# A change to a kernel

A Trainium2 kernel in Tile for eight cores. Each change is traced through the code before it is run; then its result is given, and at the end why.

## The inputs

From the reference program:

~~~python
kernel_name = 'mk_adaln_d2_jaxref_r8_0b6299'
~~~

The reference program's inputs, by name, type and shape, before any split over the cores:

~~~text
L0_attn_x: bfloat16 [2, 1024, 256]
L0_attn_Wq: bfloat16 [256, 256]
L0_attn_bq: bfloat16 [256]
L0_attn_Wk: bfloat16 [256, 256]
L0_attn_bk: bfloat16 [256]
L0_attn_Wv: bfloat16 [256, 256]
L0_attn_bv: bfloat16 [256]
L0_attn_Wo: bfloat16 [256, 256]
L0_attn_bo: bfloat16 [256]
L0_ffn_Wg: bfloat16 [256, 8]
L0_ffn_w1: bfloat16 [8, 256, 896]
L0_ffn_w3: bfloat16 [8, 256, 896]
L0_ffn_w2: bfloat16 [8, 896, 256]
L0_c: bfloat16 [2, 256]
L0_wmod: bfloat16 [256, 1536]
L1_attn_Wq: bfloat16 [256, 256]
L1_attn_Wk: bfloat16 [256, 256]
L1_attn_Wv: bfloat16 [256, 256]
L1_attn_Wo: bfloat16 [256, 256]
L1_attn_gamma: bfloat16 [16]
L1_attn_beta: bfloat16 [16]
L1_ffn_gate_w: bfloat16 [4, 16, 256]
L1_ffn_expert_w: bfloat16 [4, 16, 256, 256]
L1_c: bfloat16 [2, 256]
L1_wmod: bfloat16 [256, 1536]
~~~

## The kernel

This version passes the check below. Parts that the changes do not touch are left out, as marked.

~~~python
from contextlib import ExitStack
import numpy as np
from concourse import mybir
from concourse.kernels.custom_comms.mesh import tile_mesh_alltoall_device, tile_mesh_allgather_device
GRP = [list(range(8))]
ALL = ("core_a", "core_b", "hbm")
f32, f16, bf, i32 = mybir.dt.float32, mybir.dt.float16, mybir.dt.bfloat16, mybir.dt.int32
AF = mybir.ActivationFunctionType
OP = mybir.AluOpType
AX = mybir.AxisListType
CAP = 96
def input_shard_spec():
    hd = (("core_b", "hbm"), None)
    return {
        "L0_attn_x": (None, ALL, None),
        "L0_attn_Wq": hd, "L0_attn_Wk": hd, "L0_attn_Wv": hd,
        "L0_attn_bq": (("core_b", "hbm"),), "L0_attn_bk": (("core_b", "hbm"),),
        "L1_attn_Wq": hd, "L1_attn_Wk": hd, "L1_attn_Wv": hd,
        "L1_ffn_expert_w": (None, ALL, None, None),
    }
def _consts():
    c = {}
    sel = np.zeros((128, 192))
    pc = np.zeros((128, 128))
    for h in range(4):
        for j in range(16):
            r = 16 * h + j
            sel[r, 32 * h + j] = 1
            for jj in range(16):
                pc[r, 32 * h + jj] = (1.0 if j == jj else 0.0) - 1.0 / 16
        for i in range(8):
            e, o = 16 * h + 2 * i, 16 * h + 2 * i + 1
            sel[o, 32 * h + 16 + 2 * i] = -1
            sel[e, 32 * h + 16 + 2 * i + 1] = 1
    sel[0:64, 128:192] = np.eye(64)
    fold = np.zeros((128, 128))
    for h in range(4):
        for j in range(16):
            for a in (0, 16):
                for b in (0, 16):
                    fold[32 * h + a + j, 32 * h + b + j] = 1
    blk = np.zeros((128, 4))
    rep = np.zeros((128, 64))
    for h in range(4):
        blk[32 * h:32 * h + 16, h] = 1 / 16
        for j in range(16):
            rep[j, 16 * h + j] = 1
    inv = 1.0 / 10000.0 ** (np.arange(8) / 8)
    fr = inv[:, None] * np.arange(1024)[None]
    cs = np.tile(np.concatenate([np.repeat(np.cos(fr), 2, 0), np.repeat(np.sin(fr), 2, 0)]), (4, 1))
    eye = np.eye(128)
    c["early"] = [("idh", eye, f16), ("sel", sel, bf), ("fold", fold, f16)]
    c["rope"] = [("rope", cs, f16)]
    c["late"] = [("idb", eye, bf), ("tri", np.triu(np.ones((128, 128))), bf), ("pc", pc, f16), ("rep", rep, bf), ("blk", blk, f16),
                 ("ut", np.concatenate([np.triu(np.ones((128, 128)), 1), np.ones((128, 128))], 1), f16),
                 ("iota", np.tile(np.arange(CAP)[None] - 2000.0, (128, 1)), f16), ("idf", eye, f32)]
    return c
def kernel(tc, ins, outs):
    nc = tc.nc
    V, A, T, G, S = nc.vector, nc.scalar, nc.tensor, nc.gpsimd, nc.sync
    ET = mybir.EngineType
    with tc.sbuf_pool(name="cp", bufs=1) as cp, tc.sbuf_pool(name="wp", bufs=2) as wp, \
            tc.manual_schedule(engines={ET.PE, ET.Activation, ET.DVE}):
        _body(tc, ins, outs, cp, wp)
def _body(tc, ins, outs, cp, wp):
    nc = tc.nc
    V, A, T, G, S = nc.vector, nc.scalar, nc.tensor, nc.gpsimd, nc.sync
    def sb(shape, dt, name, **kw):
        return cp.tile(shape, dt, name=name, **kw)
    def after(dma, inst):
        tc.add_manual_dep(dma.ins, inst.ins.name, mybir.DependencyInfo(mybir.DependencyClass.Sync, mybir.DependencyReason.DATA), reason="pace the loads")
    cons = {}
    CON = _consts()
    def load_consts(eng, group):
        parts = []
        for n, a, dt in CON[group]:
            parts.append(np.ascontiguousarray(np.asarray(a).astype(mybir.dt.np(dt))).view(np.uint16))
        a = np.ascontiguousarray(np.concatenate(parts, 1))
        t = sb([128, a.shape[1]], bf, "c_" + group, tag="c_" + group)
        d = nc.inline_tensor(a.view(mybir.dt.np(bf)), name="k_" + group)
        r = eng.dma_start(out=t[:], in_=d[:, :])
        o = 0
        for (n, _, dt), p in zip(CON[group], parts):
            w = p.shape[1]
            cons[n] = t[:, o:o + w].bitcast(dt) if dt != bf else t[:, o:o + w]
# ... lines 86 to 91 left out
        A.dma_start(out=c4[:, 0, :, b], in_=ins["L0_c"][b, :].rearrange("(k p) -> p k", p=128))
# ... lines 93 to 97 left out
        G.dma_start(out=c4[:, 1, :, b], in_=ins["L1_c"][b, :].rearrange("(k p) -> p k", p=128))
# ... lines 99 to 103 left out
        G.dma_start(out=bqk[:, i:i + 1], in_=ins["L0_attn_b" + n][:].unsqueeze(1))
# ... lines 105 to 115 left out
    onesh = sb([128, 128], f16, "onesh")
# ... lines 117 to 123 left out
    V0 = sb([128, 8, 4, 17], f16, "V0")
# ... lines 125 to 129 left out
    def late_loads():
        r = [S.dma_start(out=ewr[:], in_=ins["L1_ffn_expert_w"][:, :, :, :].rearrange("l e (h o) d -> o l e h d", h=2)),
             S.dma_start(out=wmod[:, 1], in_=ins["L1_wmod"][:, :].rearrange("(k p) n -> p k n", p=128)),
             S.dma_start(out=wo[:, 1], in_=ins["L1_attn_Wo"][:, :].rearrange("(k p) n -> p k n", p=128)),
             S.dma_start(out=gwr[:], in_=ins["L1_ffn_gate_w"][:, :, :].rearrange("l e d -> e l d")),
             S.dma_start(out=wgb[:], in_=ins["L0_ffn_Wg"][:, :].rearrange("(k p) n -> p k n", p=128)),
             S.dma_start(out=gbt0[:, 0:1], in_=ins["L1_attn_gamma"][:].unsqueeze(1)),
             S.dma_start(out=gbt0[:, 1:2], in_=ins["L1_attn_beta"][:].unsqueeze(1))]
        for i, n in enumerate("qkv"):
            r.append(S.dma_start(out=qkv[1][:, i], in_=ins["L1_attn_W" + n][:, :]))
        return r
    w1, w3, w2 = [], [], []
    moe_srcs = []
    def alloc_moe(hf):
        t1_ = sb([128, 4, 2, 896], bf, "w1_%d" % hf, tag="s1_%d" % hf)
        t3_ = sb([128, 4, 2, 896], bf, "w3_%d" % hf, tag="s3_%d" % hf)
        t2_ = sb([128, 4, 7, 256], bf, "w2_%d" % hf, tag="s2_%d" % hf)
        for i in range(4):
            w1.append(t1_[:, i])
            w3.append(t3_[:, i])
            w2.append(t2_[:, i])
    def load_moe(j):
        e = j // 3
        if j % 12 == 0:
            alloc_moe(j // 12)
        dst, n = ((w1, "w1"), (w3, "w3"), (w2, "w2"))[j % 3]
        return S.dma_start(out=dst[e], in_=ins["L0_ffn_" + n][e, :, :].rearrange("(k p) n -> p k n", p=128))
    def sqrt_preload():
        A.activation(tiny[:, 1:2], tiny[:, 0:1], AF.Sqrt)
    def exp_preload():
        A.activation(tiny[:, 1:2], tiny[:, 0:1], AF.Exp)
    def ln_stats(xt):
        st = wp.tile([128, 2, 6], f32, name="st", tag="st")
        mv = wp.tile([128, 2, 2], f32, name="mv", tag="mv")
        for b in range(2):
            V.bn_stats(st[:, b, :], xt[:, b, :])
        for b in range(2):
            V.bn_aggr(mv[:, b, :], st[:, b, :])
        r = wp.tile([128, 2], f32, name="rs", tag="rs")
        A.activation(r[:], mv[:, :, 1], AF.Sqrt, bias=eps[:])
        return mv, r
    cur = {}
    npool = [0]
    def phase(nbig, nsm):
        if "st" in cur:
            cur["st"].close()
        st = ExitStack()
        npool[0] += 1
        if nbig:
            cur["b"] = st.enter_context(tc.psum_pool(name="pb%d" % npool[0], bufs=nbig))
        cur["s"] = st.enter_context(tc.psum_pool(name="ps%d" % npool[0], bufs=nsm))
        cur["st"] = st
    def big(name):
        return cur["b"].tile([128, 2, 512], f32, name=name, tag="big")
    def sm(name, dt=f32):
        return cur["s"].tile([128, 512 if dt == f32 else 1024], dt, name=name, tag="sm")
    phase(1, 6)
    if True:
        c8 = c4[:].rearrange("p l k b -> p (l k b)")
        e4 = sb([128, 8], f32, "e4")
        sTf = sT_ = sb([128, 2, 2, 2], f16, "sT")
        def silu_c(l):
            o = slice(4 * l, 4 * l + 4)
            V.tensor_scalar(e4[:, o], e4[:, o], 1.0, None, OP.add)
            V.reciprocal(e4[:, o], e4[:, o])
            V.tensor_tensor(sT_[:].rearrange("p l k b -> p (l k b)")[:, o], c8[:, o], e4[:, o], OP.mult)
        exp_preload()
        A.activation(e4[:, 0:4], c8[:, 0:4], AF.Exp, scale=-1.0)
        sqrt_preload()
        st = wp.tile([128, 2, 6], f32, name="st", tag="st")
        mv = wp.tile([128, 2, 2], f32, name="mv", tag="mv")
# ... lines 201 to 206 left out
        r0 = wp.tile([128, 2], f32, name="rs", tag="rs")
        A.activation(r0[:], mv[:, :, 1], AF.Sqrt, bias=eps[:])
        exp_preload()
        A.activation(e4[:, 4:8], c8[:, 4:8], AF.Exp, scale=-1.0)
        xn0 = sb([128, 2, 256], f16, "xn0")
        V.reciprocal(r0[:], r0[:])
        for b in range(2):
            V.tensor_scalar(xn0[:, b, :], x[:, b, :], mv[:, b, 0:1], r0[:, b:b + 1], OP.subtract, OP.mult)
        modT = sb([128, 2, 6, 2, 2], f32, "modT")
        pm_ = {}
        def mod_mm(l, mods):
            pm = sm("pm%d" % l)
            for m in mods:
                for ch in range(2):
                    for k in range(2):
                        T.matmul(pm[:, (m * 2 + ch) * 2:(m * 2 + ch) * 2 + 2], lhsT=wmod[:, l, k, m * 256 + ch * 128:m * 256 + ch * 128 + 128],
                                 rhs=sT[:, l, k, :], start=(k == 0), stop=(k == 1))
            pm_[l, mods[0]] = pm
        def mod_fin(l, mods):
# ... lines 226 to 228 left out
            for m in mods:
                if m in (1, 4):
                    V.tensor_scalar(modT[:, l, m], modT[:, l, m], 1.0, None, OP.add)
                if m in (2, 5):
                    u = wp.tile([128, 4], f32, name="u", tag="gu")
                    g2 = wp.tile([128, 4], f32, name="g2", tag="gg")
# ... lines 235 to 240 left out
        def bc_diag(l, m):
            d = wp.tile([128, 2, 2, 128], f16, name="dg", tag="dg", bufs=2)
            for b in range(2):
                for ch in range(2):
                    V.tensor_scalar(d[:, b, ch, :], cons["idh"], modT[:, l, m, ch, b:b + 1], None, OP.mult)
            dgs[l, m] = d
        def bc_mm(l, m):
            pm = sm("pbc")
            T.matmul(pm[:], lhsT=onesh[:], rhs=dgs[l, m][:].rearrange("p b c f -> p (b c f)"), start=True, stop=True)
            pm_["bc", l, m] = pm
        def bc_fin(l, m, out):
            V.tensor_copy(out[:], pm_["bc", l, m][:].rearrange("p (b d) -> p b d", b=2))
        def send_h(l, xn):
            hs = wp.tile([128, 8, 2, 128], f16, name="hs", tag="hs", bufs=1)
            h1 = wp.tile([128, 2, 2, 128], f16, name="h1", tag="h1", bufs=1)
# ... lines 256 to 268 left out
            hT = wp.tile([128, 8, 2, 128], f16, name="hT", tag="hT", bufs=1)
# ... lines 270 to 273 left out
        hT = send_h(0, xn0)
        WT0 = sb([128, 2, 320], bf, "WT0")
        pw = big("pw0")
        sel = cons["sel"]
        for k in range(2):
            ks = slice(128 * k, 128 * k + 128)
            for i in range(2):
                T.matmul(pw[:, k, 128 * i:128 * i + 128], lhsT=qkv[0][:, i, ks], rhs=sel[0:64, 0:128], start=True, stop=True)
            T.matmul(pw[:, k, 256:320], lhsT=qkv[0][:, 2, ks], rhs=sel[0:64, 128:192], start=True, stop=True)
        V.tensor_copy(WT0[:, 0], pw[:, 0, 0:320])
        A.copy(WT0[:, 1], pw[:, 1, 0:320])
        pbias = sm("pbias")
        T.matmul(pbias[:, 0:2], lhsT=sel[0:64, 0:128], rhs=bqk[:], start=True, stop=True)
        bias = sb([128, 4], f32, "bias")
        V.tensor_copy(bias[:, 0:2], pbias[:, 0:2])
        mod_mm(0, [2, 3, 4, 5])
        mod_fin(0, [2, 3, 4, 5])
        silu_c(1)
        WoT = [sb([128, 2, 256], bf, "WoT%d" % l) for l in range(2)]
        def wo_mm(l):
            pt = sm("ptw", bf)
            for k in range(2):
                for oh in range(2):
                    T.transpose(pt[:, k * 256 + oh * 128:k * 256 + oh * 128 + 128], wo[:, l, oh, 128 * k:128 * k + 128], cons["idb"])
            pm_["wo", l] = pt
        def wo_fin(l):
            V.tensor_copy(WoT[l][:], pm_["wo", l][:, 0:512].rearrange("p (k o) -> p k o", k=2))
        Osb = sb([128, 8, 4, 16], f16, "Osb")
        Oall = sb([128, 8, 64], f16, "Oall")
        iters = []
        def attention(l, QT, KT, Vt, dq, bg):
            pend = []
            del iters[:]
            def pv(item):
                P, i, qc, hp, q0, Ops = item
                for hh in range(2):
                    h = 2 * hp + hh
                    for j in range(q0 // 128, 4):
                        T.matmul(Ops[:, (j * 4 + h) * 17:(j * 4 + h) * 17 + 17], lhsT=P[:, hh, j * 128 - q0:j * 128 - q0 + 128],
                                 rhs=Vt[:, i, h, :], start=False, stop=(i == 4 * qc + j), skip_group_check=True)
                if i == 4 * qc + 3 and hp == 1:
                    o3 = Ops[:, 0:272].rearrange("p (n c) -> p n c", c=17)
                    rc = wp.tile([128, 16], f32, name="rc", tag="rc")
                    if dq is None:
                        V.reciprocal(rc[:], o3[:, :, 16])
                    else:
                        V.tensor_tensor(rc[:], o3[:, :, 16], dq[:, 16 * qc:16 * qc + 16], OP.add)
                        V.reciprocal(rc[:], rc[:])
                    V.tensor_tensor(Osb[:, 4 * qc:4 * qc + 4].rearrange("p j h c -> p (j h) c"), o3[:, :, 0:16],
                                    rc[:].unsqueeze(2).to_broadcast([128, 16, 16]), OP.mult)
            n = 0
            for qc in range(2):
                Ops = sm("Ops")
                T.matmul(Ops[:, 0:272], lhsT=zrow[:, 0:128], rhs=zrow[:, 0:272], start=True, stop=True, skip_group_check=True)
                for i in range(4 * qc + 4):
                    q0 = max(0, i - 4 * qc) * 128
                    w = 512 - q0
                    Sts = []
                    for hp in range(2):
                        St = big("St")
                        Sts.append(St)
                        for hh in range(2):
                            h = 2 * hp + hh
                            T.matmul(St[:, hh, 0:w], lhsT=KT[32 * h:32 * h + 32, 128 * i:128 * i + 128],
                                     rhs=QT[32 * h:32 * h + 32, 512 * qc + q0:512 * qc + 512], start=True, stop=True)
                    for hp in range(2):
                        St = Sts[hp]
                        P = wp.tile([128, 2, 512], bf, name="P", tag="P", bufs=4)
                        if l == 0:
                            iters.append(A.activation(P[:, :, 0:w], St[:, :, 0:w], AF.Exp, scale=0.25))
                        elif i < 4 * qc and n % 3 == 2:
                            sq = wp.tile([128, 2, 512], bf, name="sq", tag="hs", bufs=1)
                            V.tensor_copy(sq[:], St[:])
                            V.tensor_tensor(P[:], sq[:], sq[:], OP.mult)
                        else:
                            iters.append(A.activation(P[:, :, 0:w], St[:, :, 0:w], AF.Square))
                        if i >= 4 * qc:
                            V.tensor_tensor(P[:, :, 0:128], P[:, :, 0:128], cons["tri"].unsqueeze(1).to_broadcast([128, 2, 128]), OP.mult)
                        pend.append((P, i, qc, hp, q0, Ops))
                        for f in bg.get(n, ()):
                            f()
                        n += 1
                    while len(pend) > 2:
                        pv(pend.pop(0))
            while pend:
                pv(pend.pop(0))
        def out_proj(l, WoG, res, xo):
            pts = [sm("pto", f16), sm("pto", f16)]
            for b in range(2):
                for k in range(2):
                    T.transpose(pts[b][:, k * 128:(k + 1) * 128],
                                Oall[:, 4 * b + 2 * k:4 * b + 2 * k + 2, :], cons["idh"])
            OT = wp.tile([128, 4, 128], f16, name="OT", tag="OT", bufs=1)
            V.tensor_copy(OT[:, 0:2], pts[0][:, 0:256].rearrange("p (n t) -> p n t", n=2))
            A.copy(OT[:, 2:4], pts[1][:, 0:256].rearrange("p (n t) -> p n t", n=2))
            pos_ = [sm("po"), sm("po")]
            for b in range(2):
                for k in range(2):
                    T.matmul(pos_[b][:, 0:256], lhsT=OT[:, 2 * b + k, :], rhs=WoG[:, b, k, :], start=(k == 0), stop=(k == 1))
            for b in range(2):
                V.tensor_tensor(xo[:, b, :], pos_[b][:, 0:256], res[:, b, :], OP.add)
        rope = cons["rope"]
        QT = sb([128, 1024], f16, "QT", tag="QT")
        KT = sb([128, 1024], f16, "KT", tag="KT")
        def proj_T(hT, WT, c0, c, out):
            for k in range(2):
                T.matmul(out, lhsT=WT[:, k, c0:c0 + 128], rhs=hT[:, 4 * c:4 * c + 4, k, :], start=(k == 0), stop=(k == 1))
        def proj_V(hT, WT, c0, name):
            pv_ = sm(name)
            for i in range(8):
                for k in range(2):
                    T.matmul(pv_[:, 64 * i:64 * i + 64], lhsT=hT[:, i, k, :], rhs=WT[:, k, c0:c0 + 64], start=(k == 0), stop=(k == 1))
            return pv_
        kst = [None, None]
        def qk_a(c):
            cs = slice(512 * c, 512 * c + 512)
            pk = sm("pk")
            proj_T(hT, WT0, 128, c, pk[:])
            pq = sm("pq")
            proj_T(hT, WT0, 0, c, pq[:])
            kst[c] = wp.tile([128, 512], f16, name="kst", tag="kst", bufs=2)
            V.scalar_tensor_tensor(kst[c][:], pk[:], bias[:, 1:2], rope[:, cs], OP.add, OP.mult)
            V.scalar_tensor_tensor(QT[:, cs], pq[:], bias[:, 0:1], rope[:, cs], OP.add, OP.mult)
        def qk_b(c, eng):
            cs = slice(512 * c, 512 * c + 512)
            pf = sm("pf")
            T.matmul(pf[:], lhsT=cons["fold"], rhs=kst[c][:], start=True, stop=True)
            if eng is A:
                A.copy(KT[:, cs], pf[:])
            else:
                V.tensor_copy(KT[:, cs], pf[:])
        bc_diag(0, 2)
        qk_a(0)
        pv0 = proj_V(hT, WT0, 256, "pv0")
        qk_b(0, A)
        V.tensor_copy(V0[:, :, :, 0:16], pv0[:].rearrange("p (i h c) -> p i h c", i=8, h=4))
        bc = {k: sb([128, 2, 256], f32, "bc_" + k) for k in ("sb0", "cb0", "gb0", "gb1")}
        ga = {}
        WoG = [sb([128, 2, 2, 256], f16, "WoG%d" % l) for l in range(2)]
        xres = sb([128, 2, 256], f32, "xres")
        def ga_tile(l):
            ga[l] = sb([128, 2, 256], f32, "ga%d" % l, tag="ga")
            return ga[l]
        def wog(l):
            for b in range(2):
                G.tensor_tensor(WoG[l][:, b], WoT[l][:], ga[l][:, b, :].unsqueeze(1).to_broadcast([128, 2, 256]), OP.mult)
        def xres_mm():
            pr = sm("pr")
            for k in range(2):
                T.matmul(pr[:, 0:256], lhsT=bvc[:, k:k + 1].to_broadcast([128, 128]), rhs=WoT[0][:, k, :], start=(k == 0), stop=(k == 1))
            pm_["xr"] = pr
        def xres_fin():
            tb = wp.tile([128, 256], f32, name="tb", tag="tb", bufs=1)
            V.tensor_tensor(tb[:], pm_["xr"][:, 0:256], bob[:], OP.add)
            G.tensor_tensor(xres[:], ga[0][:], tb[:].unsqueeze(1).to_broadcast([128, 2, 256]), OP.mult)
            G.tensor_tensor(xres[:], xres[:], x[:], OP.add)
        wsend = [sb([128, 1024], bf, "wsend%d" % l) for l in range(4)]
        EW = []
        def ew_mm(l):
            pt = sm("pte", bf)
            for dh in range(2):
                for e in range(2):
                    for oh in range(2):
                        o = dh * 512 + e * 256 + oh * 128
                        T.transpose(pt[:, o:o + 128], ewr[:, l, e, oh, 128 * dh:128 * dh + 128], cons["idb"])
            pm_["ew", l] = pt
        def ew_fin(l):
            pt = pm_["ew", l]
            A.copy(wsend[l][:], pt[:])
        gwT = sb([128, 4, 2, 32], f16, "gwT")
        def gw_mm():
            pt = sm("ptg", bf)
            for l in range(4):
                for k in range(2):
                    o = (l * 2 + k) * 16
                    T.transpose(pt[:, o:o + 16], gwr[:, l, 128 * k:128 * k + 128], cons["idb"][0:16, 0:16])
            pm_["gw"] = pt
        def gw_fin():
            gsrc = pm_["gw"][:, 0:128].rearrange("p (l k e) -> p l k e", l=4, k=2)
            V.tensor_copy(gwT[:, :, :, 0:16], gsrc)
            V.tensor_scalar(gwT[:, :, :, 16:32], gsrc, -1.0, None, OP.mult)
# ... lines 455 to 459 left out
        def wt1_a():
            pg = sm("pgb")
            T.matmul(pg[0:64, 0:2], lhsT=cons["rep"][0:16, :], rhs=gbt0[:], start=True, stop=True)
            V.tensor_copy(gbt[:], pg[0:64, 0:2])
            V.tensor_copy(bet[:], gbt[:, 1:2])
            V.tensor_scalar(mG[:], cons["pc"][0:64, :], gbt[:, 0:1], None, OP.mult)
        def wt1_b():
            pw0, pw1 = sm("pw1a"), sm("pw1b")
            for k, pw in enumerate((pw0, pw1)):
                ks = slice(128 * k, 128 * k + 128)
                for i in range(2):
                    T.matmul(pw[:, 128 * i:128 * i + 128], lhsT=qkv[1][:, i, ks], rhs=mG[:], start=True, stop=True)
                T.matmul(pw[:, 256:320], lhsT=qkv[1][:, 2, ks], rhs=sel[0:64, 128:192], start=True, stop=True)
            T.matmul(pw1[:, 320:321], lhsT=cons["pc"][0:64, :], rhs=bet[:], start=True, stop=True)
            pm_["wt1"] = (pw0, pw1)
        def wt1_c():
            for k in range(2):
                V.tensor_copy(WT1[:, k], pm_["wt1"][k][:, 0:320])
            V.tensor_copy(bias[:, 3:4], pm_["wt1"][1][:, 320:321])
        loads = [0]
        def nload():
            if loads[0] < 24:
                r = load_moe(loads[0])
                if iters:
                    after(r, iters[-1])
                loads[0] += 1
        wgp = sb([128, 2, 2, 16], f32, "wgp")
        s01 = sb([128, 2, 16], f32, "s01")
        def wgp_a():
            V.tensor_copy(wgf[:], wgb[:])
            for b in range(2):
                for k in range(2):
                    V.tensor_scalar(wgp[:, b, k, 0:8], wgf[:, k, :], modT[:, 0, 4, k, b:b + 1], None, OP.mult)
                    V.tensor_scalar(wgp[:, b, k, 8:16], wgf[:, k, :], modT[:, 0, 3, k, b:b + 1], None, OP.mult)
        def wgp_b():
            p = sm("ps01")
            for b in range(2):
                for k in range(2):
                    T.matmul(p[:, 16 * b:16 * b + 16], lhsT=onesf[:], rhs=wgp[:, b, k, :], start=(k == 0), stop=(k == 1))
            V.tensor_copy(s01[:], p[:, 0:32].rearrange("p (b e) -> p b e", b=2))
        bc_mm(0, 2)
        wo_mm(0)
        bc_fin(0, 2, ga_tile(0))
        wo_fin(0)
        wog(0)
        xres_mm()
        xres_fin()
        phase(3, 2)
        bg = {
            0: [lambda: [after(r, iters[-1]) for r in late_loads()]],
            1: [lambda: qk_a(1)],
            3: [lambda: qk_b(1, V)],
            8: [lambda: bc_diag(0, 3)],
            10: [lambda: bc_diag(0, 4)],
            12: [wgp_a],
            14: [wgp_b],
            17: [lambda: bc_mm(0, 3)],
            18: [lambda: bc_fin(0, 3, bc["sb0"])],
            19: [lambda: bc_mm(0, 4), lambda: bc_diag(0, 5)],
            20: [lambda: bc_fin(0, 4, bc["cb0"])],
        }
        for it in (5, 7, 8, 10, 11, 13, 14, 16, 17, 19, 20, 22):
            bg.setdefault(it, []).append(nload)
        attention(0, QT, KT, V0, None, bg)
        sqrt_preload()
        tile_mesh_alltoall_device(tc, Oall[:], Osb[:].rearrange("p j h c -> p j (h c)"), replica_groups=GRP)
        phase(2, 4)
        mod_mm(1, [0, 1, 2, 3, 4, 5])
        bc_mm(0, 5)
        wt1_a()
        mod_fin(1, [0, 1, 2, 3, 4, 5])
        bc_fin(0, 5, bc["gb0"])
        ew_mm(3)
        ew_fin(3)
        x2 = sb([128, 2, 256], f32, "x2", tag="x2")
        out_proj(0, WoG[0], xres, x2)
        x2T = sb([128, 4, 128], f32, "x2T", tag="QT")
        ptx = [sm("ptx"), sm("ptx")]
        st = wp.tile([128, 2, 6], f32, name="st", tag="st")
        mv = wp.tile([128, 2, 2], f32, name="mv", tag="mv")
        r = wp.tile([128, 2], f32, name="rs", tag="rs")
        for b in range(2):
            for k in range(2):
                T.transpose(ptx[b][:, k * 128:(k + 1) * 128], x2[:, b, 128 * k:128 * k + 128], cons["idf"])
            V.bn_stats(st[:, b, :], x2[:, b, :])
        ew_mm(0)
        A.copy(x2T[:, 0:2], ptx[0][:, 0:256].rearrange("p (n t) -> p n t", n=2))
        V.bn_aggr(mv[:, 0, :], st[:, 0, :])
        lastx2 = V.bn_aggr(mv[:, 1, :], st[:, 1, :])
        A.activation(r[:], mv[:, :, 1], AF.Sqrt, bias=eps[:])
        V.tensor_copy(x2T[:, 2:4], ptx[1][:, 0:256].rearrange("p (n t) -> p n t", n=2))
        pl = sm("pl")
# ... lines 552 to 554 left out
        V.reciprocal(r[:], r[:])
        nrm = sb([128, 2], f32, "nrm")
        V.scalar_tensor_tensor(nrm[:], mv[:, :, 0], -1.0, r[:], OP.mult, OP.mult)
        exp_preload()
        ew_fin(0)
        lg = sb([128, 2, 8], f32, "lg")
        mx = sb([128, 2, 8], f32, "mx")
        mask = sb([128, 2, 8], f16, "mask")
        lg0 = sb([128, 2, 8], f32, "lg0")
        for b in range(2):
            V.scalar_tensor_tensor(lg0[:, b, :], s01[:, b, 0:8], nrm[:, b:b + 1], s01[:, b, 8:16], OP.mult, OP.add)
        for b in range(2):
            V.scalar_tensor_tensor(lg[:, b, :], pl[:, 8 * b:8 * b + 8], r[:, b:b + 1], lg0[:, b, :], OP.mult, OP.add)
        while loads[0] < 24:
            r_ = load_moe(loads[0])
            after(r_, lastx2)
            loads[0] += 1
        for b in range(2):
            V.max(mx[:, b, :], lg[:, b, :])
        for b in range(2):
            V.tensor_scalar(mask[:, b, :], lg[:, b, :], mx[:, b, 1:2], None, OP.is_ge)
        ut = cons["ut"]
        pp = sm("pp")
        T.matmul(pp[:, 0:8], lhsT=ut[:, 0:128], rhs=mask[:, 0, :], start=True, stop=True)
        T.matmul(pp[:, 8:16], lhsT=ut[:, 0:128], rhs=mask[:, 1, :], start=True, stop=False)
        T.matmul(pp[:, 8:16], lhsT=ut[:, 128:256], rhs=mask[:, 0, :], start=False, stop=True)
        nm = sb([128, 2], f32, "nm")
        V.tensor_scalar(nm[:], mx[:, :, 0], -1.0, None, OP.mult)
        ex = sb([128, 2, 8], f32, "ex")
        for b in range(2):
            A.activation(ex[:, b, :], lg[:, b, :], AF.Exp, bias=nm[:, b:b + 1])
        A.activation(tiny[:, 1:2], tiny[:, 0:1], AF.Silu)
        h2 = sb([128, 2, 256], f32, "h2", tag="KT")
        h2h = sb([128, 2, 256], f16, "h2h")
        for b in range(2):
            V.scalar_tensor_tensor(h2[:, b, :], x2[:, b, :], mv[:, b, 0:1], bc["cb0"][:, b, :], OP.subtract, OP.mult)
        ew_mm(1)
        ew_fin(1)
        pos = sb([128, 2, 8], f16, "pos")
        V.scalar_tensor_tensor(pos[:].rearrange("p b e -> p (b e)"), mask[:].rearrange("p b e -> p (b e)"), -2000.0, pp[:, 0:16], OP.mult, OP.add)
        Sel = wp.tile([128, 2, 8, CAP], f16, name="Sel", tag="hT", bufs=1)
        for b in range(2):
            V.tensor_tensor(Sel[:, b], cons["iota"].unsqueeze(1).to_broadcast([128, 8, CAP]),
                            pos[:, b, :].unsqueeze(2).to_broadcast([128, 8, CAP]), OP.is_equal)
            V.scalar_tensor_tensor(h2h[:, b, :], h2[:, b, :], r[:, b:b + 1], bc["sb0"][:, b, :], OP.mult, OP.add)
        ew_mm(2)
        ew_fin(2)
        Xg = wp.tile([128, 2, 8, CAP], f16, name="Xg", tag="hs", bufs=1)
        for hf in range(2):
            for k in range(2):
                px = sm("px")
                for b in range(2):
                    T.matmul(px[:, 0:384], lhsT=h2h[:, b, 128 * k:128 * k + 128], rhs=Sel[:, b, 4 * hf:4 * hf + 4, :], start=(b == 0), stop=(b == 1))
                o = Xg[:, k, 4 * hf:4 * hf + 4, :]
                i_ = px[:, 0:384].rearrange("p (e s) -> p e s", e=4)
                if k == 0:
                    V.tensor_copy(o, i_)
                else:
                    A.copy(o, i_)
        V.tensor_tensor(ex[:], ex[:], mask[:], OP.mult)
        sm2 = sb([128, 2], f32, "sm2")
        V.reduce_sum(sm2[:], ex[:], axis=AX.X)
        V.reciprocal(sm2[:], sm2[:])
        cw = sb([128, 2, 8], f16, "cw")
        for b in range(2):
            V.tensor_scalar(cw[:, b, :], ex[:, b, :], sm2[:, b:b + 1], None, OP.mult)
        SelT = sb([CAP, 2, 8, 128], f16, "SelT")
        def selT_mm(b):
            pt = sm("psel", f16)
            for e in range(8):
                T.transpose(pt[0:CAP, 128 * e:128 * e + 128], Sel[:, b, e, :], cons["idh"])
            V.tensor_copy(SelT[:, b], pt[0:CAP, :].rearrange("p (e t) -> p e t", e=8))
        wsl = sb([CAP, 8], f32, "wsl")
        def make_wsl():
            pz = sm("pz")
            for e in range(8):
                for b in range(2):
                    T.matmul(pz[0:CAP, e:e + 1], lhsT=Sel[:, b, e, :], rhs=cw[:, b, e:e + 1], start=(b == 0), stop=(b == 1))
            V.tensor_copy(wsl[:], pz[0:CAP, 0:8])
        pc2 = [None, None]
        gt = {}
        yt = {}
        def moe_up(e):
            a, b = big("mA"), big("mB")
            for dst, w in ((a, w1[e]), (b, w3[e])):
                for m in range(7):
                    d = dst[:, m // 4, (m % 4) * CAP:(m % 4) * CAP + CAP]
                    for k in range(2):
                        T.matmul(d, lhsT=w[:, k, 128 * m:128 * m + 128], rhs=Xg[:, k, e, :], start=(k == 0), stop=(k == 1))
            sl = wp.tile([128, 7 * CAP], f32, name="sl", tag="P", bufs=4)
            g = wp.tile([128, 7 * CAP], f16, name="g", tag="g")
            for hf, n in ((0, 4), (1, 3)):
                o = slice(4 * CAP * hf, 4 * CAP * hf + n * CAP)
                A.activation(sl[:, o], a[:, hf, 0:n * CAP], AF.Silu)
                V.tensor_tensor(g[:, o], b[:, hf, 0:n * CAP], sl[:, o], OP.mult)
            gt[e] = g
        def moe_down(e):
            py = sm("py")
            for m in range(7):
                T.matmul(py[0:CAP, 0:256], lhsT=gt[e][:, CAP * m:CAP * m + CAP], rhs=w2[e][:, m, :], start=(m == 0), stop=(m == 6))
            y = wp.tile([CAP, 2, 256], f16, name="y", tag="y")
            for b in range(2):
                V.scalar_tensor_tensor(y[:, b, :], py[0:CAP, 0:256], wsl[:, e:e + 1], bc["gb0"][0:CAP, b, :], OP.mult, OP.mult)
            yt[e] = y
        def moe_comb(e):
            if e == 0:
                pc2[0] = sm("pc0")
                pc2[1] = sm("pc1")
            for b in range(2):
                T.matmul(pc2[b][:, 0:256], lhsT=SelT[:, b, e, :], rhs=yt[e][:, b, :], start=(e == 0), stop=(e == 7))
        def gather_ew(l):
            EW.append(sb([128, 8, 1024], bf, "EW%d" % l, tag=("s1_0", "s3_0", "s2_0", "s1_1")[l]))
            tile_mesh_allgather_device(tc, EW[l][:], wsend[l][:], "R p f -> S p R f", replica_groups=GRP)
        for e in range(8):
            moe_up(e)
            if e == 0:
                selT_mm(0)
                make_wsl()
                selT_mm(1)
            else:
                moe_down(e - 1)
            if e > 1:
                moe_comb(e - 2)
        moe_down(7)
        sqrt_preload()
        moe_comb(6)
        moe_comb(7)
        x3 = sb([128, 2, 256], f32, "x3")
        for b in range(2):
            V.tensor_tensor(x3[:, b, :], pc2[b][:, 0:256], x2[:, b, :], OP.add)
        mv, r = ln_stats(x3)
        V.reciprocal(r[:], r[:])
        xn1 = sb([128, 2, 256], f16, "xn1")
        for b in range(2):
            V.tensor_scalar(xn1[:, b, :], x3[:, b, :], mv[:, b, 0:1], r[:, b:b + 1], OP.subtract, OP.mult)
        hT = send_h(1, xn1)
        for l in range(3):
            gather_ew(l)
        QT1 = sb([128, 1024], f16, "QT1", tag="QT")
        KT1 = sb([128, 1024], f16, "KT1", tag="KT")
        q2 = sb([128, 2, 2, 512], f16, "q2", tag="c_rope")
        rk = sb([128, 2, 16], f32, "rk")
        dq = sb([128, 32], f32, "dq")
        V1 = sb([128, 8, 4, 17], bf, "V1")
        l1 = {}
        phase(1, 6)
        wt1_b()
        wt1_c()
        wo_mm(1)
        bc_diag(1, 2)
        wo_fin(1)
        bc_mm(1, 2)
        gw_mm()
        bc_diag(1, 5)
        bc_fin(1, 2, ga_tile(1))
        wog(1)
        gw_fin()
        bc_mm(1, 5)
        bc_fin(1, 5, bc["gb1"])
        def l1_qk(c):
            cs = slice(512 * c, 512 * c + 512)
            pk = sm("pk1")
            proj_T(hT, WT1, 128, c, pk[:])
            pq = sm("pq1")
            proj_T(hT, WT1, 0, c, pq[:])
            A.activation(KT1[:, cs], pk[:], AF.Identity, bias=bias[:, 3:4])
            V.tensor_scalar(QT1[:, cs], pq[:], bias[:, 3:4], None, OP.add)
            V.tensor_tensor(q2[:, c, 1, :], QT1[:, cs], QT1[:, cs], OP.mult)
            V.tensor_tensor(q2[:, c, 0, :], KT1[:, cs], KT1[:, cs], OP.mult)
# ... lines 724 to 747 left out
    if True:
# ... lines 749 to 755 left out
        for b in range(2):
            V.tensor_scalar(h4[:, b, :], x4[:, b, :], mv[:, b, 0:1], r[:, b:b + 1], OP.subtract, OP.mult)
            hTt[b] = wp.tile([128, 2, 128], f16, name="fT%d" % b, tag="fT%d" % b)
# ... lines 759 to 770 left out
        def gate(l, b):
# ... lines 772 to 774 left out
            m8 = wp.tile([128, 8], f32, name="m8", tag="m8")
            V.max(m8[:], pg[:, 0:16])
            nm8 = wp.tile([128, 1], f32, name="nm8", tag="nm8")
            V.tensor_reduce(nm8[:], pg[:, 16:32], axis=AX.X, op=OP.min)
            E = wp.tile([128, 16], f32, name="E", tag="E")
            se = wp.tile([128, 1], f32, name="se", tag="se")
            mk = wp.tile([128, 16], f32, name="mk", tag="mk")
# ... lines 782 to 784 left out
        def gate2(b):
            mk, E, se = state[b]
            V.reciprocal(se[:], se[:])
            wd[b] = wp.tile([128, 16], f32, name="wd", tag="wd%d" % b)
            V.scalar_tensor_tensor(wd[b][:], E[:], se[:], mk[:], OP.mult, OP.mult)
        def tail(l, b, ca, cb, acp):
            if l < 3:
                hn = wp.tile([128, 256], f16, name="hn", tag="hn")
# ... lines 793 to 795 left out
                nT = wp.tile([128, 2, 128], f16, name="nT", tag="fT%d" % b)
# ... lines 797 to 800 left out
            else:
# ... lines 802 to 804 left out
                ob = wp.tile([128, 256], bf, name="ob", tag="ob%d" % b)
# ... lines 806 to 814 left out
        for l in range(4):
            for b in range(2):
                ca = wp.tile([128, 256], f32, name="ca", tag="ca")
                cb = wp.tile([128, 256], f32, name="cb", tag="cb")
                tps = []
                for p in range(8):
# ... lines 821 to 827 left out
                    if p < 4:
                        tp = wp.tile([128, 2, 256], f32, name="tp", tag="P", bufs=4)
# ... lines 830 to 832 left out
                        if p == 2:
                            acp = wp.tile([128, 2, 256], f32, name="acp", tag="acp")
# ... lines 835 to 848 left out
~~~

## The check

Each version is built for the chip and then run in the instruction-level simulator with its race detector on. The run must end, and the outputs must be finite and agree with the reference within bounds. A version can fail by a data race, a semaphore race, a deadlock, NaN or inf, wrong values, a read of memory that it has not written, or a refusal by the build. The simulator fills memory that was never written with NaN and refuses most reads of bytes that still belong to an earlier tile. Tile gives a tile its slot at its first write; tiles of one tag take their slots in the order in which the code first writes them, while other ready work may be reordered; a deadlock over slots is found when the kernel is built.

## Change 1, to the kernel above

~~~diff
--- before.py
+++ after.py
@@ -9,6 +9,7 @@
 OP = mybir.AluOpType
 AX = mybir.AxisListType
 CAP = 96
+SAFE = 60.0
 def input_shard_spec():
     hd = (("core_b", "hbm"), None)
     return {
@@ -45,13 +46,17 @@
         blk[32 * h:32 * h + 16, h] = 1 / 16
         for j in range(16):
             rep[j, 16 * h + j] = 1
+    nrm = np.zeros((128, 8))
+    for h in range(4):
+        nrm[32 * h:32 * h + 32, h] = 2 ** 0.5 / 4
+        nrm[32 * h:32 * h + 32, 4 + h] = 2 ** -0.5 / 4
     inv = 1.0 / 10000.0 ** (np.arange(8) / 8)
     fr = inv[:, None] * np.arange(1024)[None]
     cs = np.tile(np.concatenate([np.repeat(np.cos(fr), 2, 0), np.repeat(np.sin(fr), 2, 0)]), (4, 1))
     eye = np.eye(128)
     c["early"] = [("idh", eye, f16), ("sel", sel, bf), ("fold", fold, f16)]
     c["rope"] = [("rope", cs, f16)]
-    c["late"] = [("idb", eye, bf), ("tri", np.triu(np.ones((128, 128))), bf), ("pc", pc, f16), ("rep", rep, bf), ("blk", blk, f16),
+    c["late"] = [("idb", eye, bf), ("tri", np.triu(np.ones((128, 128))), bf), ("pc", pc, f16), ("rep", rep, bf), ("nrm", nrm, bf), ("blk", blk, f16),
                  ("ut", np.concatenate([np.triu(np.ones((128, 128)), 1), np.ones((128, 128))], 1), f16),
                  ("iota", np.tile(np.arange(CAP)[None] - 2000.0, (128, 1)), f16), ("idf", eye, f32)]
     return c
@@ -301,7 +306,7 @@
         Osb = sb([128, 8, 4, 16], f16, "Osb")
         Oall = sb([128, 8, 64], f16, "Oall")
         iters = []
-        def attention(l, QT, KT, Vt, dq, bg):
+        def attention(l, QT, KT, Vt, dq, bg, rowmax=None, causal=None):
             pend = []
             del iters[:]
             def pv(item):
@@ -335,7 +340,14 @@
                         for hh in range(2):
                             h = 2 * hp + hh
                             T.matmul(St[:, hh, 0:w], lhsT=KT[32 * h:32 * h + 32, 128 * i:128 * i + 128],
-                                     rhs=QT[32 * h:32 * h + 32, 512 * qc + q0:512 * qc + 512], start=True, stop=True)
+                                     rhs=QT[32 * h:32 * h + 32, 512 * qc + q0:512 * qc + 512], start=True, stop=rowmax is None)
+                            if rowmax is not None:
+                                for j in range(q0 // 128, 4):
+                                    d = St[:, hh, 128 * j - q0:128 * j - q0 + 128]
+                                    if i == 4 * qc + j:
+                                        T.matmul(d, lhsT=causal[:], rhs=cons["idb"], start=False, stop=False, skip_group_check=True)
+                                    T.matmul(d, lhsT=rowmax[:, h, 4 * qc + j:4 * qc + j + 1].to_broadcast([128, 128]), rhs=cons["idb"],
+                                             start=False, stop=True, skip_group_check=True)
                     for hp in range(2):
                         St = Sts[hp]
                         P = wp.tile([128, 2, 512], bf, name="P", tag="P", bufs=4)
@@ -385,14 +397,34 @@
                     T.matmul(pv_[:, 64 * i:64 * i + 64], lhsT=hT[:, i, k, :], rhs=WT[:, k, c0:c0 + 64], start=(k == 0), stop=(k == 1))
             return pv_
         kst = [None, None]
-        def qk_a(c):
+        def softmax_exact():
+            causal = wp.tile([128, 128], bf, name="causal", tag="causal", bufs=1)
+            pt = sm("pct", bf)
+            T.transpose(pt[:, 0:128], cons["tri"], cons["idb"])
+            V.tensor_scalar(causal[:], pt[:, 0:128], 1.0, 1e30, OP.subtract, OP.mult)
+            rmax = wp.tile([128, 4, 8], f32, name="rmax", tag="rmax", bufs=1)
+            rowmax = wp.tile([128, 4, 8], bf, name="rowmax", tag="rowmax", bufs=1)
+            for h in range(4):
+                for q in range(8):
+                    ps = big("Sq")
+                    for c in range(q // 4 + 1):
+                        n = min(512, 128 * (q + 1) - 512 * c)
+                        T.matmul(ps[:, c, 0:n], lhsT=QT[32 * h:32 * h + 32, 128 * q:128 * q + 128], rhs=KT[32 * h:32 * h + 32, 512 * c:512 * c + n], start=True, stop=True)
+                    d = ps[:, q // 4, 128 * (q % 4):128 * (q % 4) + 128]
+                    V.tensor_tensor(d, d, causal[:], OP.add)
+                    V.tensor_reduce(rmax[:, h, q:q + 1], ps[:].rearrange("p a b -> p (a b)")[:, 0:128 * (q + 1)], axis=AX.X, op=OP.max)
+            V.tensor_scalar(rowmax[:], rmax[:], -1.0, None, OP.mult)
+            attention(0, QT, KT, V0, None, {}, rowmax, causal)
+        def qk_k(c):
             cs = slice(512 * c, 512 * c + 512)
             pk = sm("pk")
             proj_T(hT, WT0, 128, c, pk[:])
+            kst[c] = wp.tile([128, 512], f16, name="kst", tag="kst", bufs=2)
+            V.scalar_tensor_tensor(kst[c][:], pk[:], bias[:, 1:2], rope[:, cs], OP.add, OP.mult)
+        def qk_q(c):
+            cs = slice(512 * c, 512 * c + 512)
             pq = sm("pq")
             proj_T(hT, WT0, 0, c, pq[:])
-            kst[c] = wp.tile([128, 512], f16, name="kst", tag="kst", bufs=2)
-            V.scalar_tensor_tensor(kst[c][:], pk[:], bias[:, 1:2], rope[:, cs], OP.add, OP.mult)
             V.scalar_tensor_tensor(QT[:, cs], pq[:], bias[:, 0:1], rope[:, cs], OP.add, OP.mult)
         def qk_b(c, eng):
             cs = slice(512 * c, 512 * c + 512)
@@ -403,9 +435,10 @@
             else:
                 V.tensor_copy(KT[:, cs], pf[:])
         bc_diag(0, 2)
-        qk_a(0)
+        qk_k(0)
+        qk_q(0)
+        qk_b(0, A)
         pv0 = proj_V(hT, WT0, 256, "pv0")
-        qk_b(0, A)
         V.tensor_copy(V0[:, :, :, 0:16], pv0[:].rearrange("p (i h c) -> p i h c", i=8, h=4))
         bc = {k: sb([128, 2, 256], f32, "bc_" + k) for k in ("sb0", "cb0", "gb0", "gb1")}
         ga = {}
@@ -497,30 +530,53 @@
                 for k in range(2):
                     T.matmul(p[:, 16 * b:16 * b + 16], lhsT=onesf[:], rhs=wgp[:, b, k, :], start=(k == 0), stop=(k == 1))
             V.tensor_copy(s01[:], p[:, 0:32].rearrange("p (b e) -> p b e", b=2))
-        bc_mm(0, 2)
-        wo_mm(0)
-        bc_fin(0, 2, ga_tile(0))
-        wo_fin(0)
-        wog(0)
-        xres_mm()
-        xres_fin()
+        sqn = sb([128, 2, 1024], bf, "sqn", tag="c_rope")
+        mxn = sb([128, 2], f32, "mxn")
+        fl = sb([128, 1], f16, "fl")
+        flag = sb([128, 2], i32, "flag")
+        flv = {}
+        def guard_sq():
+            G.tensor_tensor(sqn[:, 0], QT[:], QT[:], OP.mult)
+            G.tensor_tensor(sqn[:, 1], KT[:], KT[:], OP.mult)
+        def guard_mm():
+            pn = sm("pn")
+            for w in range(2):
+                for i in range(8):
+                    T.matmul(pn[:, 32 * w + 4 * i:32 * w + 4 * i + 4], lhsT=sqn[:, w, 128 * i:128 * i + 128], rhs=cons["nrm"][:, 4 * w:4 * w + 4], start=True, stop=True)
+            V.tensor_reduce(mxn[:, 0:1], pn[:, 0:64], axis=AX.X, op=OP.max)
+            V.tensor_scalar(fl[:], mxn[:, 0:1], SAFE, None, OP.is_gt)
+        def guard_flag():
+            pn = sm("pn")
+            T.matmul(pn[0:1, 0:1], lhsT=fl[:], rhs=onesh[:, 0:1], start=True, stop=True)
+            V.tensor_copy(flag[0:1, 0:1], pn[0:1, 0:1])
+        def load_flag(i):
+            ET = mybir.EngineType
+            flv[i] = nc.values_load(flag[0:1, i:i + 1], engines=(ET.PE, ET.Activation, ET.DVE), min_val=0, max_val=256,
+                                    skip_runtime_bounds_check_because="a count of at most 256 rows")
         phase(3, 2)
         bg = {
             0: [lambda: [after(r, iters[-1]) for r in late_loads()]],
-            1: [lambda: qk_a(1)],
-            3: [lambda: qk_b(1, V)],
+            1: [lambda: qk_k(1)],
+            3: [lambda: qk_q(1)],
+            5: [lambda: qk_b(1, V), guard_sq],
             8: [lambda: bc_diag(0, 3)],
-            10: [lambda: bc_diag(0, 4)],
-            12: [wgp_a],
-            14: [wgp_b],
-            17: [lambda: bc_mm(0, 3)],
-            18: [lambda: bc_fin(0, 3, bc["sb0"])],
-            19: [lambda: bc_mm(0, 4), lambda: bc_diag(0, 5)],
-            20: [lambda: bc_fin(0, 4, bc["cb0"])],
+            10: [lambda: bc_mm(0, 2), lambda: bc_fin(0, 2, ga_tile(0))],
+            11: [lambda: wo_mm(0), lambda: wo_fin(0), lambda: wog(0)],
+            12: [xres_mm, xres_fin, lambda: bc_diag(0, 4)],
+            13: [lambda: bc_mm(0, 3), lambda: bc_fin(0, 3, bc["sb0"])],
+            14: [lambda: bc_mm(0, 4), lambda: bc_fin(0, 4, bc["cb0"])],
+            15: [wgp_a],
+            16: [wgp_b],
+            17: [lambda: bc_diag(0, 5)],
+            18: [guard_mm],
+            20: [guard_flag],
+            22: [lambda: load_flag(0)],
         }
         for it in (5, 7, 8, 10, 11, 13, 14, 16, 17, 19, 20, 22):
             bg.setdefault(it, []).append(nload)
         attention(0, QT, KT, V0, None, bg)
+        with tc.If(flv[0] > 0):
+            softmax_exact()
         sqrt_preload()
         tile_mesh_alltoall_device(tc, Oall[:], Osb[:].rearrange("p j h c -> p j (h c)"), replica_groups=GRP)
         phase(2, 4)
@@ -575,6 +631,8 @@
             V.tensor_scalar(mask[:, b, :], lg[:, b, :], mx[:, b, 1:2], None, OP.is_ge)
         ut = cons["ut"]
         pp = sm("pp")
+        for b in range(2):
+            T.matmul(pp[:, 16:24], lhsT=ut[:, 128:256], rhs=mask[:, b, :], start=(b == 0), stop=(b == 1))
         T.matmul(pp[:, 0:8], lhsT=ut[:, 0:128], rhs=mask[:, 0, :], start=True, stop=True)
         T.matmul(pp[:, 8:16], lhsT=ut[:, 0:128], rhs=mask[:, 1, :], start=True, stop=False)
         T.matmul(pp[:, 8:16], lhsT=ut[:, 128:256], rhs=mask[:, 0, :], start=False, stop=True)
@@ -593,24 +651,30 @@
         pos = sb([128, 2, 8], f16, "pos")
         V.scalar_tensor_tensor(pos[:].rearrange("p b e -> p (b e)"), mask[:].rearrange("p b e -> p (b e)"), -2000.0, pp[:, 0:16], OP.mult, OP.add)
         Sel = wp.tile([128, 2, 8, CAP], f16, name="Sel", tag="hT", bufs=1)
-        for b in range(2):
+        Xg = wp.tile([128, 2, 8, CAP], f16, name="Xg", tag="hs", bufs=1)
+        def make_sel(b):
             V.tensor_tensor(Sel[:, b], cons["iota"].unsqueeze(1).to_broadcast([128, 8, CAP]),
                             pos[:, b, :].unsqueeze(2).to_broadcast([128, 8, CAP]), OP.is_equal)
+        def make_xg():
+            for hf in range(2):
+                for k in range(2):
+                    px = sm("px")
+                    for b in range(2):
+                        T.matmul(px[:, 0:384], lhsT=h2h[:, b, 128 * k:128 * k + 128], rhs=Sel[:, b, 4 * hf:4 * hf + 4, :], start=(b == 0), stop=(b == 1))
+                    o = Xg[:, k, 4 * hf:4 * hf + 4, :]
+                    i_ = px[:, 0:384].rearrange("p (e s) -> p e s", e=4)
+                    if k == 0:
+                        V.tensor_copy(o, i_)
+                    else:
+                        A.copy(o, i_)
+        for b in range(2):
+            make_sel(b)
             V.scalar_tensor_tensor(h2h[:, b, :], h2[:, b, :], r[:, b:b + 1], bc["sb0"][:, b, :], OP.mult, OP.add)
         ew_mm(2)
         ew_fin(2)
-        Xg = wp.tile([128, 2, 8, CAP], f16, name="Xg", tag="hs", bufs=1)
-        for hf in range(2):
-            for k in range(2):
-                px = sm("px")
-                for b in range(2):
-                    T.matmul(px[:, 0:384], lhsT=h2h[:, b, 128 * k:128 * k + 128], rhs=Sel[:, b, 4 * hf:4 * hf + 4, :], start=(b == 0), stop=(b == 1))
-                o = Xg[:, k, 4 * hf:4 * hf + 4, :]
-                i_ = px[:, 0:384].rearrange("p (e s) -> p e s", e=4)
-                if k == 0:
-                    V.tensor_copy(o, i_)
-                else:
-                    A.copy(o, i_)
+        make_xg()
+        V.tensor_reduce(mxn[:, 1:2], pp[:, 16:24], axis=AX.X, op=OP.max)
+        V.tensor_copy(flag[0:1, 1:2], mxn[0:1, 1:2])
         V.tensor_tensor(ex[:], ex[:], mask[:], OP.mult)
         sm2 = sb([128, 2], f32, "sm2")
         V.reduce_sum(sm2[:], ex[:], axis=AX.X)
@@ -662,6 +726,22 @@
                 pc2[1] = sm("pc1")
             for b in range(2):
                 T.matmul(pc2[b][:, 0:256], lhsT=SelT[:, b, e, :], rhs=yt[e][:, b, :], start=(e == 0), stop=(e == 7))
+        def moe_more():
+            for _ in range(-(-256 // CAP) - 1):
+                V.tensor_scalar(pos[:], pos[:], -float(CAP), None, OP.add)
+                for b in range(2):
+                    make_sel(b)
+                make_xg()
+                selT_mm(0)
+                selT_mm(1)
+                make_wsl()
+                for e in range(8):
+                    moe_up(e)
+                    moe_down(e)
+                    for b in range(2):
+                        pm = sm("pmore")
+                        T.matmul(pm[:, 0:256], lhsT=SelT[:, b, e, :], rhs=yt[e][:, b, :], start=True, stop=True)
+                        V.tensor_tensor(x2[:, b, :], x2[:, b, :], pm[:, 0:256], OP.add)
         def gather_ew(l):
             EW.append(sb([128, 8, 1024], bf, "EW%d" % l, tag=("s1_0", "s3_0", "s2_0", "s1_1")[l]))
             tile_mesh_allgather_device(tc, EW[l][:], wsend[l][:], "R p f -> S p R f", replica_groups=GRP)
@@ -675,10 +755,14 @@
                 moe_down(e - 1)
             if e > 1:
                 moe_comb(e - 2)
+        load_flag(1)
         moe_down(7)
         sqrt_preload()
         moe_comb(6)
         moe_comb(7)
+        with tc.If(flv[1] > CAP):
+            moe_more()
+            sqrt_preload()
         x3 = sb([128, 2, 256], f32, "x3")
         for b in range(2):
             V.tensor_tensor(x3[:, b, :], pc2[b][:, 0:256], x2[:, b, :], OP.add)
~~~

### Trace

1. Hunks in order.
   - `SAFE = 60.0`; `nrm` constant, 8 bf16 columns, inside `c_late`.
   - `attention` gains `rowmax`, `causal`: extra matmuls into `St`.
   - `softmax_exact` is new: tags `causal`, `rmax`, `rowmax`; PSUM `pct`, `Sq`. `qk_a` splits into `qk_k`, `qk_q`.
   - Prologue: `qk_b(0, A)` moves before `proj_V`.
   - `sqn` (tag `c_rope`), `mxn`, `fl`, `flag`, guard functions, `load_flag`; `bg` is re-timed; a `tc.If` follows attention.
   - `pp[:, 16:24]` is a new matmul group; `make_sel`, `make_xg`; `mxn[:, 1:2]`, `flag[0:1, 1:2]`.
   - `moe_more`, `load_flag(1)`, a second `tc.If`.

2. `c_late` layout. In 2-byte units: idb 128, tri 128, pc 128, rep 64, nrm 8, blk 4, ut 256, iota 96, so `idf` begins at 812, byte 1624. 1624 / 4 = 406, so the float32 view stays aligned. `nrm` uses rows 0..127 and columns 0..7, as `cons["nrm"][:, 4 * w:4 * w + 4]` reads.

3. Slot of `c_rope`. The rope tile is 1024 f16, 2048 B; `sqn` is 2*1024 bf16, 4096 B; the existing `q2` is 2*2*512 f16, also 4096 B. The slot does not grow. Could `sqn` land on rope while it is still read? The last reads are `rope[:, cs]` in `qk_k(1)` at n=1 and `qk_q(1)` at n=3. The first write of `sqn` is `guard_sq` at n=5, behind `qk_b(1, V)`. The `sb` call before attention takes no slot. `q2` is first written in layer 1, after `guard_mm` read `sqn` at n=18. The order is consistent.

4. Does `guard_sq` read all of QT and KT after they are written? Columns 0..511 come from the prologue. QT's second half is written at n=3, KT's second half by `V.tensor_copy(KT[:, cs], pf[:])` at n=5, listed before `guard_sq`. Attention itself first needs columns 512 and up at n=8. GpSimd reads and writes SBUF only. Closed.

5. PSUM in `phase(3, 2)`: 3*2 + 2 = 8 banks. `Ops` of qc=0 holds one `sm` slot.
   - n=1: `pk` takes the second and is freed by the first `scalar_tensor_tensor`. n=3: `pq`. n=5: `pf`. One at a time.
   - n=8, 9: qc=1 writes its own `Ops` while the old one still has two pending `pv` items (i=3, hp 0 and 1). Both slots are taken. Does anything at n=8 or 9 ask for a third? `bc_diag(0, 3)` and `nload` use no PSUM.
   - After n=9 `pend` holds four items; two are popped, the second meets `i == 4 * qc + 3 and hp == 1`, and the old `Ops` is read and freed.
   - n=10: `pbc` gets that slot. n=11 `ptw`, n=12 `pr`, n=13 and 14 `pbc`, n=16 `ps01`, n=18 and 20 `pn`: each is read by VectorE in the same background step, before the next is written. No slot cycle forms.

6. Tag `dg`, two slots: diagonals (0,2), (0,3) at n=8, (0,4) at n=12, (0,5) at n=17. The third needs (0,2) read, done by `bc_mm(0, 2)` at n=10; the fourth needs (0,3) read, done at n=13. `bc_mm(0, 5)` still runs after attention. Closed.

7. Moved producers. `ga_tile(0)` is written at n=10; `wog(0)` reads it and `WoT[0]` at n=11; `xres_mm` reads `WoT[0]` at n=12; `xres_fin` reads `ga[0]`. `out_proj` is called with `WoG[0]` and `xres` after the all-to-all. `wgp_a` at n=15 reads `wgb`, whose load is issued at n=0. `s01` is ready by n=16, long before the router. Every producer still precedes its reader.

8. Guard values. `pn[:, 32w+4i : +4]` for w 0..1, i 0..7 covers columns 0..63 exactly; `tensor_reduce` reads 0:64. `fl` is f16 0/1; the matmul with `onesh[:, 0:1]` gives a count in [0, 128], copied to int32 `flag[0:1, 0:1]`. The fill of `onesh` is in left-out lines. `load_flag(0)` at n=22 comes after the n=20 write. `flag` column 1 is written before `load_flag(1)`.

9. First `tc.If`. Its body uses TensorE, VectorE and ScalarE only, the three engines that get the register; the all-to-all stays outside, so cores that branch differently still meet in it. If taken: `causal` is 0 on k<=q and -1e30 elsewhere. Its matmul against `idb` yields the transpose, matching `St`'s [k, q]. `lhsT=rowmax[...]` broadcast yields -max[q] in every row. For q=5, c=0 writes 512 columns, c=1 writes 256, and the reduction reads 768: nothing unwritten is read. PSUM in-place add has one PSUM tensor input and a float32 output; the Trainium skill's PSUM page allows 4-byte VectorE writes and one PSUM input.

10. Accumulation inside that path: `start=True` covers all w columns of the bank, then `start=False` adds. The PSUM page of the Trainium skill says a matmul without `first_mm` adds where the bit is set, so the sum is right. The default call keeps `stop=rowmax is None`, True.

11. `pp`. The new group 16:24 runs start and stop before the group 0:8 starts. The later start clears bits of the bank, not data, by the same page; nothing accumulates into 16:24 afterwards, so the counts survive. `pp` now lives until after `make_xg`: it holds one of four `sm` slots, while `pte` and `px` rotate through the others, each evacuated promptly. No stall cycle.

12. MoE extras. At `moe_more`, `pc0` and `pc1` hold two of four `sm` slots; `px`, `psel`, `pz`, `py`, `pmore` pass through the other two. `mA`, `mB` take both `big` slots. `Sel` and `Xg` are rewritten in place; the next `hT` and `hs` tiles are made by `send_h(1, xn1)` after the If. `gather_ew`, which reuses the weight slots, also follows it. `pos` minus 96: rank 96 gives -2000, the first iota entry; values below -2048 may round in f16 but are outside [-2000, -1905]. `x2` gets the additions before `x3` reads it.

13. ScalarE tables: `sqrt_preload()` ends the second If. A call outside covers the untaken path. The Trainium skill says a load is placed before every activation that needs one, so order affects time only.

14. Space. New SBUF is 256 + 128 + 64 B for the softmax tiles, 16 B of constants and three tiny tiles, about 0.6 KiB. The total cannot be formed from the printed lines.

15. Weighing. No fault is met on the ordinary path. The riskiest new access is `sqn` in the rope slot, closed by the last rope read at n=3 against the write at n=5; next is the `sm` squeeze at n=8 and 9, closed because no PSUM tile is requested there. What remains is how the builder accepts the two conditional blocks. The forecast is that the version passes.

Verdict before the run: it passes the check (chance of passing: 77 in 100).

### Result

The version deadlocked.

~~~text
concourse.bass_interp.DeadlockException: Deadlock detected!
Tile hT_3015 (needed by I-3017, InstRemoteDMABroadcastHostgenTriggerAnt from custom_comms/mesh.py::135) is waiting for a slot of tag 'hT' (without tag= or offset=, a tile's tag is its name) of pool 'wp' (bufs=1); all of that tag's slots are held by Sel_1541.
Tile px_2026 (needed by I-2022, BassTileConditionalBlock from kernel.py::763) is waiting for a slot of tag 'sm' of pool 'ps3' (bufs=4); only 2 of that tag's slots are held (by pc0_1752, pc1_1753), but this control-flow block can't start until as many are free as its body uses.
If the tiles on a line above must be live at the same time, raise bufs= for their tag or give some of them another tag.
Core 0, ins I-2987, InstTensorTensor from kernel.py::768 deadlocked waiting for instruction I-2981, InstTensorTensor from kernel.py::744 to complete in instruction I-2987
Core 0, ins I-2987, InstTensorTensor from kernel.py::768 deadlocked waiting for instruction I-2022, BassTileConditionalBlock from kernel.py::763 to start in instruction I-2987
Core 0, ins I-2988, InstTensorTensor from kernel.py::768 deadlocked waiting for instruction I-2984, InstTensorTensor from kernel.py::744 to complete in instruction I-2988
Core 0, ins I-2988, InstTensorTensor from kernel.py::768 deadlocked waiting for instruction I-2987, InstTensorTensor from kernel.py::768 to start in instruction I-2988
Core 0, ins I-2991, InstBNStats from kernel.py::170 deadlocked waiting for instruction I-2987, InstTensorTensor from kernel.py::768 to complete in instruction I-2991
Core 0, ins I-2991, InstBNStats from kernel.py::170 deadlocked waiting for instruction I-2988, InstTensorTensor from kernel.py::768 to start in instruction I-2991
Core 0, ins I-2992, InstBNStats from kernel.py::170 deadlocked waiting for instruction I-2991, InstBNStats from kernel.py::170 to start in instruction I-2992
[cut]
~~~

## Trying a fix

The message says that the conditional block I-2022 at kernel.py::763, the second `tc.If`, cannot start: its body uses more `sm` slots of `ps3` than the two that `pc0_1752` and `pc1_1753` leave free of four. Their last readers are the `x3` additions (I-2987 and I-2988, line 768), which stand after the block and need it for `x2`, written at line 744. Neither side can go first. `Sel_1541`, used by the body, therefore keeps the slot that `hT_3015` wants. The cause is putting `tc.If(flv[1] > CAP)` between `moe_comb(7)` and the `x3` additions; step 12 let the body rotate through two slots. A repair must read both accumulators before the block. PSUM has no spare bank: `phase(2, 4)` takes all eight. The first `tc.If` follows the last `Ops` reader. The printed message is cut.

~~~diff
--- before.py
+++ after.py
@@ -742,5 +742,5 @@
                         pm = sm("pmore")
                         T.matmul(pm[:, 0:256], lhsT=SelT[:, b, e, :], rhs=yt[e][:, b, :], start=True, stop=True)
-                        V.tensor_tensor(x2[:, b, :], x2[:, b, :], pm[:, 0:256], OP.add)
+                        V.tensor_tensor(x3[:, b, :], x3[:, b, :], pm[:, 0:256], OP.add)
         def gather_ew(l):
             EW.append(sb([128, 8, 1024], bf, "EW%d" % l, tag=("s1_0", "s3_0", "s2_0", "s1_1")[l]))
@@ -761,10 +761,10 @@
         moe_comb(6)
         moe_comb(7)
+        x3 = sb([128, 2, 256], f32, "x3")
+        for b in range(2):
+            V.tensor_tensor(x3[:, b, :], pc2[b][:, 0:256], x2[:, b, :], OP.add)
         with tc.If(flv[1] > CAP):
             moe_more()
             sqrt_preload()
-        x3 = sb([128, 2, 256], f32, "x3")
-        for b in range(2):
-            V.tensor_tensor(x3[:, b, :], pc2[b][:, 0:256], x2[:, b, :], OP.add)
         mv, r = ln_stats(x3)
         V.reciprocal(r[:], r[:])
~~~

Both accumulators are read before the block, so all four `sm` slots and both `big` slots come free, and the body adds its overflow rows to the finished `x3`. No tile or byte is added, and the untaken path computes the same sum. The `g`, `y` and `P` slots have also had their last readers. What remains is a second fault hidden by the deadlock, in the register loads or in left-out code; that keeps the chance below certainty. Chance of passing: 83 in 100.

The patched version stopped with an error in the simulator.

~~~text
concourse.bass_interp.WorkerFailure: Worker process crashed during simulation: 1 (exit code 1), 2 (exit code 1), 3 (exit code 1), 4 (exit code 1)
Worker 1 raised RuntimeError: Attempt to read from psum tensor St_895 but that data is in the middle of an accumulation group.
(The other workers' errors are in this exception's `raised`, and on stderr.)
~~~

### A second try, on top of the first

The first try's deadlock is gone: the build completes, and a second fault that it hid shows in worker 1's simulation, on `St_895`. The other workers' errors are not printed. In the ordinary call `stop=rowmax is None` is True, so an open `St` group can only come from `softmax_exact`. There the wide matmul opens columns 0:w with `stop=False` and its check on. The only `stop=True` comes from 128-column matmuls with `skip_group_check=True`. They cover every column, yet the group still counts as open when `AF.Exp` reads it; likely such matmuls leave the tracked group alone. A repair must close the group at its checked opener. `Ops` shows the accepted form: `start=True, stop=True`, then additions with `start=False`, all of them with `skip_group_check=True`. The PSUM page of the Trainium skill says that `last_mm` leaves the written-bits set, so these still accumulate.

~~~diff
--- before.py
+++ after.py
@@ -341,5 +341,5 @@
                             h = 2 * hp + hh
                             T.matmul(St[:, hh, 0:w], lhsT=KT[32 * h:32 * h + 32, 128 * i:128 * i + 128],
-                                     rhs=QT[32 * h:32 * h + 32, 512 * qc + q0:512 * qc + 512], start=True, stop=rowmax is None)
+                                     rhs=QT[32 * h:32 * h + 32, 512 * qc + q0:512 * qc + 512], start=True, stop=True)
                             if rowmax is not None:
                                 for j in range(q0 // 128, 4):
~~~

The opener now ends its own checked group, and the causal and row-maximum terms follow in queue order as in `Ops`, before ScalarE reads the bank. Each slice ends with `stop=True`, so either reading of the flag leaves it closed. No slot or byte is added, and the ordinary call is unchanged. The risk is that the exact branch really runs on some core, so its values, and perhaps those of `moe_more`, are tested for the first time. Chance of passing: 80 in 100.

The patched version passed the check.

The pass confirms that, with `pc0` and `pc1` read before the block and the opener closed, the version runs (the patched version was not run on a chip). Moving the `x3` additions cures the deadlock and gives up nothing of the change. `stop=True` only quiets the check: the same products are summed. "A repair must close the group at its checked opener" is too strong. "A repair must read both accumulators before the block" is too strong as well: the message asks only for as many free `sm` slots as the body uses, and does not give that number. Whether `moe_more` ran is not shown.

## Why change 1 failed

Two rules decide the case. The message of the deadlock gives the first: a control-flow block starts only when as many slots of each tag are free as the tiles first written in its body use. Before the change this stretch held no block, so the two accumulators waited for nothing but their own matmuls.

The second is the simulator's: it refuses a read inside an accumulation group that it counts as open. The runs fit a group opened by a checked matmul with `stop=False` that later `stop=True` matmuls under `skip_group_check=True` do not close. Before the change every `St` matmul had `stop=True`. On trn2 `last_mm` has no observable effect, by the PSUM page of the Trainium skill, so this second fault is one of the check's bookkeeping.

On a chip. The build stops while the instructions are being ordered, so no program exists and nothing reaches a chip.

The trace in hindsight. Step 12 went wrong: "`px`, `psel`, `pz`, `py`, `pmore` pass through the other two". It assumed that tiles in a `tc.If` body rotate through whatever slots are free, as in straight code. It had the count of two held slots; asking what the whole body needs at its start, and who frees the rest, would have raised the cycle. Step 9 did not count slots for the first `tc.If` either, though that block comes after the last read of `Ops`.

Step 15 named the conditional blocks as what remained, then forecast a pass. Its "No fault is met on the ordinary path" was false too, because the block has to be given its slots when the kernel is built, whether or not the branch is later taken.

Step 10 was right about the sum, but looked only at the written-bits. It did not ask whether the simulator would count the group as closed, with the opener checked and every closing matmul under `skip_group_check=True`.

To carry over. When a change puts code that allocates pool tiles inside a Tile `tc.If`, count the slots of each tag that its body needs against those free at entry, and check that no tile holding the rest is released only by an instruction after the block. When a matmul with its group check on opens a group, do not rely on matmuls that skip the check to close it.
